# Image block: norms, involution, top-two experts, convolution and gated recurrence

A Trainium2 kernel in raw Bass, and a series of changes to it. Each change is traced through the code, then its result is given.

The kernel runs an image through one row pipeline: layer-norm statistics, a 7x7 involution, routed experts, a 3x3 convolution whose weights are composed on chip, and a gated recurrence along each row. Rows 0 to `LAG - 1` are head rows unrolled in Python; later rows run in loops on each engine, with the recurrence `LAG` rows behind. Every row is cut into `W` steps, and the tables `MAIN` and `HEAD` say at which step each piece of work is issued. `pe` fills eight PSUM banks, `dve` and `act` read them out, `pool` normalises and accumulates in SBUF, and `sp` loads and stores. All order between engines comes from counting semaphores; in the row work most thresholds are computed from the row number and the piece.

## The inputs

The reference program's inputs, by name, type and shape:

~~~text
x: float32 [4, 64, 56, 56]
L0_conv_conv1_w: float32 [16, 64]
L0_conv_bn_gamma: float32 [16]
L0_conv_bn_beta: float32 [16]
L0_conv_bn_mean: float32 [16]
L0_conv_bn_var: float32 [16]
L0_conv_conv2_w: float32 [196, 16]
L0_conv_conv2_b: float32 [196]
L0_ffn_gate_w: float32 [64, 16]
L0_ffn_gate_b: float32 [16]
L0_ffn_w1: float32 [16, 64, 128]
L0_ffn_w2: float32 [16, 64, 128]
L0_ffn_w3: float32 [16, 128, 64]
L1_conv_S1s: float32 [48, 64, 3, 3]
L1_conv_S2s: float32 [6, 72, 64]
L1_conv_U1s: float32 [6, 8, 64]
L1_conv_U2s: float32 [432, 64, 3, 3]
L1_conv_bias: float32 [64]
L1_ffn_U_i: float32 [64, 64]
L1_ffn_V_i: float32 [64, 64]
L1_ffn_b_i: float32 [64]
L1_ffn_U_f: float32 [64, 64]
L1_ffn_V_f: float32 [64, 64]
L1_ffn_b_f: float32 [64]
L1_ffn_U_c: float32 [64, 64]
L1_ffn_V_c: float32 [64, 64]
L1_ffn_b_c: float32 [64]
L1_ffn_U_o: float32 [64, 64]
L1_ffn_V_o: float32 [64, 64]
L1_ffn_b_o: float32 [64]
~~~

## The kernel

This version passes the check below. Parts that the changes do not touch are left out, as marked.

~~~python
import concourse.bass as bass
from concourse import mybir
from collections import namedtuple
from contextlib import ExitStack
F32 = mybir.dt.float32
F16 = mybir.dt.float16
I32 = mybir.dt.int32
U32 = mybir.dt.uint32
ACT = mybir.ActivationFunctionType
ALU = mybir.AluOpType
AX = mybir.AxisListType
B, C, H, W = 4, 64, 56, 56
Q = B // 2
TOK = Q * W
K7, PAD7 = 7, 3
G, GC, CR = 4, 16, 16
E, HID = 16, 128
TERMS, RANK = 6, 8
LR = TERMS * RANK
LK = 108
NK = TERMS * RANK * 9 // LK
HALF = W // 2
LN_C_EPS, LN_T_EPS, BN_EPS = 1e-6, 1e-5, 1e-5
GSCALE, WSCALE, XSCALE = 0.5, 64.0, 2.0 ** -3
O_MAX = 1.0 - 2.0 ** -24
HSCALE = 2.0 ** -14
GRID = 1.5 * 2.0 ** 13
CMHALF, CONE, CZERO, CHALF = range(4)
LEAD = 4
LAG = 6
XN_ROWS = PAD7 + H + LEAD
N3_TOP = 5
N3_ROWS = N3_TOP + H + 3
X_ROWS = H + LEAD + 1
FIRST = LEAD + 4
EG = 2
NG = E // EG
NT = K7
Places = namedtuple("Places", """MEAN MEAN_ORDER XC SQ VAR VE RSB RSC CONV1 RELU RED H1 SI H2 DB VV DBS HD W3 TAPA PA TAPD PROD CONV
LOGIT LG MAX IDX NM TANH PW GAT IXF DM DT DP DPLO DUPX X4 DUP XS OUT3 OUT2 PRE0 COPY RSE""")
def main_places():
    s = [12 + 5 * k for k in range(NG)]
    return Places(
        MEAN=(0, 1), MEAN_ORDER=(0, 1), XC=(1, 2), SQ=3, VAR=(4, 5), VE=6, RSB=(10, 11), RSC=12,
        CONV1=2, RELU=(4, 5), RED=7,
        H1=s, SI=[t + 1 for t in s], H2=[t + 1 for t in s], DB=[t + 2 for t in s], VV=[(t + 2, t + 3) for t in s],
        DBS=[t + 4 for t in s[:-1]] + [s[-1] + 3], HD=[],
        W3=[(t + 8, t + 9) for t in s[:-1]] + [(s[-1] + 5, s[-1] + 6)],
        TAPA=[t + 3 for t in s[:NT]], PA=[], TAPD=[(t + 4, t + 5) for t in s[:NT]], PROD=[(t + 4, t + 5) for t in s[:NT]],
        CONV=[2, 6, 7, 14, 19, 24, 29, 34, 39],
        LOGIT=16, LG=18, MAX=23, IDX=28, NM=24, TANH=27, PW=29,
        GAT=0, IXF=3, DM=((4, 5), (6, 8)), DT=(8, 9), DP=10, DPLO=11, DUPX=44, X4=47, DUP=54, XS=55, OUT3=54, OUT2=53,
        PRE0={51: (0, 1, 2), 52: (3, 4), 53: (5, 6), 54: (7, 8)}, COPY=None, RSE=None)
def head_places():
    s = [12 + 5 * k for k in range(NG)]
    return Places(
        MEAN=(2, 6), MEAN_ORDER=(1, 0), XC=(4, 7), SQ=8, VAR=(15, 15), VE=16, RSB=(27, 27), RSC=28,
        CONV1=0, RELU=(1, 1), RED=2,
        H1=[3] + [t + 2 for t in s[:-1]], SI=[4] + [t + 3 for t in s[:-1]], H2=[7] + [t + 3 for t in s[:-1]],
        DB=s, VV=[(t + 1, t + 1) for t in s], DBS=[], HD=[t + 3 for t in s],
        W3=[(t + 5, t + 5) for t in s],
        TAPA=[5] + [t + 4 for t in s[:NT - 1]], PA=[6] + s[1:NT], TAPD=[(t + 1, t + 1) for t in s[:NT]],
        PROD=[(t + 2, t + 2) for t in s[:NT]],
        CONV=[13, 15, 20, 25, 30, 35, 42, 45, 48],
        LOGIT=41, LG=46, MAX=47, IDX=49, NM=48, TANH=50, PW=51,
        GAT=0, IXF=0, DM=((0, 0), (0, 0)), DT=(1, 1), DP=2, DPLO=3, DUPX=50, X4=51, DUP=53, XS=54, OUT3=54, OUT2=54,
        PRE0={55: tuple(range(9))}, COPY=5, RSE=23)
OUT_FREE_AT = (13, 48)
PRODUCTS = 3 + 2 * 3
PRE1_AT = {3: (0, 1, 2, 3, 4), 6: (5, 6, 7, 8)}
SLOT = (2, 0, 1)
MAIN, HEAD = main_places(), head_places()
COMPOSE_AT = ({19: 4, 24: 4, 29: 4, 34: 4, 39: 4, 44: 4}, {14: 4, 19: 4, 24: 4, 29: 4, 34: 4, 39: 1})
SEL_AT, WMHI_AT, W3S_AT, RECHI_AT, RECNEG_AT = (29, 30), (29, 30), 31, 33, 52
CONST_AT, IDUP_AT, SELZ_AT = 30, 35, 40
WMLO_AT, WC_AT = (33, 38, 43, 48), (45, 51)
def build_program(nc, x, conv1_w, bn_gamma, bn_beta, bn_mean, bn_var, conv2_w, conv2_b, gate_w, gate_b,
                  w1, w2, w3, S1s, S2s, U1s, U2s, conv_bias, U_i, V_i, b_i, U_c, V_c, b_c, U_o, V_o, b_o, out):
    with ExitStack() as ctx:
        def sb(name, shape, dt=F32):
            return ctx.enter_context(nc.sbuf_tensor(name, shape, dt))
        def pb(name):
            return ctx.enter_context(nc.psum_tensor(name, [128, 512], F32))
        def sem(name):
            return ctx.enter_context(nc.semaphore(name))
        X = sb("X", [128, X_ROWS, Q, W])
        XN = sb("XN", [128, XN_ROWS, Q, W + 2 * PAD7])
        N3 = sb("N3", [128, N3_ROWS, Q, W + 2])
        SL = sb("SL", [128, 4, Q, W])
        XC = sb("XC", [128, 4, Q, W])
        SQ = sb("SQ", [128, 4, Q, W])
        VE = sb("VE", [TOK, 4, 2])
        RS_Y = sb("RS_Y", [TOK, 4, 2])
        RSE = sb("RSE", [TOK, 4, 2, C])
        RSB = sb("RSB", [128, 4, Q, W])
        CST = sb("CST", [128, 4])
# ... lines 97 to 108 left out
        REP = sb("REP", [33, 128])
        W2T = sb("W2T", [33, G * K7 * K7])
        BNV = sb("BNV", [CR, 4])
        BNT = sb("BNT", [CR, 4])
        BNS = sb("BNS", [CR, 2])
        BN = sb("BN", [96, 2])
        PM3 = sb("PM3", [96, 3, 2])
        PM = sb("PM", [128, 2])
        MHI = sb("MHI", [128, 1])
        MLO = sb("MLO", [128, 1])
# ... lines 119 to 122 left out
        WT = sb("WT", [128, K7 * K7, 2, G, GC], F16)
        RED = sb("RED", [128, TOK], F16)
        ACC = sb("ACC", [128, 4 * TOK])
        PD = sb("PD", [128, 4 * TOK])
        PA = sb("PA", [128, 3 * TOK])
        STG = sb("STG", [128, 2, E, HID])
        WM = sb("WM", [128, 2, 2, E, HID], F16)
        W3 = sb("W3", [128, E, C])
        GW = sb("GW", [128, 2, E])
        GB = sb("GB", [1, 2, E])
        GBB = sb("GBB", [TOK, 2, E])
        SEL = sb("SEL", [128, 2, E, HID], F16)
        DP = sb("DP", [128, TOK], F16)
        DH = sb("DH", [2 * E, TOK], F16)
        XS = sb("XS", [128, 2 * TOK], F16)
        LG = sb("LG", [TOK, 2, E])
        MX = sb("MX", [TOK, 2, 8])
        NMX = sb("NMX", [TOK, 2])
        IX = sb("IX", [TOK, 2, 8], U32)
        IXF = sb("IXF", [TOK, 2, 8])
        PT = sb("PT", [TOK, 2])
        PW = sb("PW", [TOK, 2, 2])
        DM = sb("DM", [TOK, 2, 2, E])
        IOTI = sb("IOTI", [TOK, E], I32)
        IOT = sb("IOT", [TOK, E])
        SI = sb("SI", [128, EG * 2 * TOK])
        VV = sb("VV", [128, EG * 2 * TOK])
        DBS = sb("DBS", [128, EG * 2 * TOK])
        HD = sb("HD", [128, 2, EG, 2, TOK])
# ... lines 152 to 155 left out
        WC = sb("WC", [128, 9, 128])
        CB = sb("CB", [128, 1])
        UF = sb("UF", [128, 3, C])
        UH = sb("UH", [128, 3, C], F16)
        UL = sb("UL", [128, 3, C], F16)
        UX = sb("UX", [128, 2, 3, 2, C], F16)
        BF = sb("BF", [33, 3, C])
        BH = sb("BH", [33, 3, C], F16)
        BX = sb("BX", [128, 3, 2, C], F16)
        ONEH = sb("ONEH", [128, TOK], F16)
        VF = sb("VF", [128, 3, C])
        VH = sb("VH", [128, 3, C], F16)
        VW = sb("VW", [128, 3, 2, C], F16)
        VB = sb("VB", [128, 3, 2, C], F16)
        ONE = sb("ONE", [1, TOK])
        HIST = sb("HIST", [128, W, B])
        G6 = sb("G6", [128, B, 6])
        O5 = sb("O5", [128, B, 5])
        HR = sb("HR", [128, B], F16)
        H5 = sb("H5", [128, B, 5], F16)
        OUT = sb("OUT", [128, Q, W])
        ID = sb("ID", [128, 128])
        IDUP = sb("IDUP", [128, 2, 2, 128], F16)
        MEAN = sb("MEAN", [128, 128])
        MEAN2 = sb("MEAN2", [128, 2])
        GATES = [pb(f"GATES{k}") for k in range(2)]
        CT = pb("CT")
        TAPB = pb("TAPB")
        H1B = pb("H1B")
        H2B = pb("H2B")
        DB = pb("DB")
        YB = pb("YB")
        ADD3 = CT[:, 0:12].rearrange("z (b k) -> z b k", k=3)
        CELL = CT[:, 16:28].rearrange("z (b k) -> z b k", k=3)
        TC5 = CT[:, 32:52].rearrange("z (b k) -> z b k", k=5)
        gates = [g[:, 0:HALF * B * 3].rearrange("z (k b t) -> z t b k", b=B, k=3) for g in GATES]
        REDF = TAPB[64:96, TOK:2 * TOK]
        YE, YC = YB[:, 0:TOK], YB[:, TOK:2 * TOK]
        LOGITS = YB[0:TOK, 2 * TOK:2 * TOK + 2 * E]
        DT = TAPB[0:2 * E, 0:TOK]
        X4D = GATES[0][:, 0:2 * TOK]
        def means(lstm):
            return ((H1B, H2B) if lstm else GATES)
        def variance(lstm):
            return H2B[0:TOK, 0:8] if lstm else CT[0:TOK, 128:136]
        def spread(lstm):
            return DB if lstm else GATES[1]
        def logits(lstm):
            return LOGITS if lstm else CT[0:TOK, 144:144 + 2 * E]
        def last_taps(lstm, k):
            return TAPB if lstm or k == 0 else GATES[0]
        def dispatch(lstm):
            return DT if lstm else YB[0:2 * E, 256:256 + TOK]
        def sems(names):
            return [sem(n) for n in names.split()]
        (ld_x, ld_rest, ld_w, ld_u, ld_row, ld_inv, ld_exp, set_pool, set_act, set_dve, set_pe, setup_step, mean_set, rep_set, bns_set, w2m_set, wt_set, wc_set, h_set,
         rec_scaled, rec_hi, rec_lo, rec_sub, rec_set, w3_set, wm_hi, wm_lo, lead_mean, lead_xc, lead_sq, lead_var, lead_ve, lead_rs, lead_rsb, lead_rsc, lead_xn) = sems(
            "ld_x ld_rest ld_w ld_u ld_row ld_inv ld_exp set_pool set_act set_dve set_pe setup_step mean_set rep_set bns_set w2m_set wt_set wc_set h_set "
            "rec_scaled rec_hi rec_lo rec_sub rec_set w3_set wm_hi wm_lo lead_mean lead_xc lead_sq lead_var lead_ve lead_rs lead_rsb lead_rsc lead_xn")
        (mean_done, xc_done, sq_done, var_done, ve_done, rs_step, rsb_done, rsc_done, xn_done, xn4_done, xd_step, cp_ready, cp_step) = \
            norm_sems = sems(
            "mean_done xc_done sq_done var_done ve_done rs_step rsb_done rsc_done xn_done xn4_done xd_step cp_ready cp_step")
        (conv1_done, relu_done, redlo_done, tapa_done, cpa_done, pa_done, tapd_done, prod_done, acc_step, slot1_done) = inv_sems = sems(
            "conv1_done relu_done redlo_done tapa_done cpa_done pa_done tapd_done prod_done acc_step slot1_done")
        (logit_done, gat_ready, gat_step, nm_done, tanh_done, pw_done, ixf_done, dm_done, dT_done, dp_step, dup_done,
# ... lines 221 to 232 left out
        E_SKIP, C_SKIP = 2, 4
# ... lines 234 to 237 left out
        N_X = 2 * Q
# ... lines 239 to 242 left out
        def col(v):
            return v.rearrange("(a b) -> a b", b=1)
        def row(v):
            return v.rearrange("(a b) -> a b", a=1)
        halves = [slice(64 * p, 64 * p + 64) for p in range(2)]
        REC_SCALES = ((slice(0, 1), GSCALE), (slice(1, 3), 0.5 * GSCALE))
        def x_loads(a, b):
            return [(X[64 * p:64 * p + 64, a:b, q, :], x_dram[p, :, q, a:b, :]) for p in range(2) for q in range(Q)]
# ... lines 251 to 268 left out
        def _(sp):
            sp.wait_ge(set_pool, 4)
            for dst, src in inv_loads[2:]:
                sp.dma_start(dst, src).then_inc(ld_inv, 16)
            for n, c in enumerate(counted):
                sp.sem_inc(c, 16 if c is ostored else 1 + left_out.get(c, 0))
                if n == len(counted) // 2:
                    for dst, src in inv_loads[:2]:
                        sp.dma_start(dst, src).then_inc(ld_inv, 16)
            for dst, src in row_loads:
                sp.dma_start(dst, src).then_inc(ld_row, 16)
            for dst, src in u_loads:
                sp.dma_start(dst, src).then_inc(ld_u, 16)
            for dst, src in exp_loads:
                sp.dma_start(dst, src).then_inc(ld_exp, 16)
            for dst, src in w_loads:
                sp.dma_start(dst, src).then_inc(ld_w, 16)
            for dst, src in x_loads(FIRST, H):
                sp.dma_start(dst, src).then_inc(ld_rest, 16)
            with sp.Fori(0, H) as r:
                sp.wait_ge(oadd_done, 1 + 2 * r + 2)
                for p in range(2):
                    sp.dma_start(out_v[p, :, r, :, :], OUT[64 * p:64 * p + 64, :, :]).then_inc(ostored, 16)
            sp.wait_ge(ostored, 16 + 32 * H)
        def rows(engine, a, b):
            return nc.Fori(a, b, engines=bass.OrderedEngineSet([engine.engine]), hint_back_edge=True,
                           head_slot={engine.engine: 0})
# ... lines 296 to 301 left out
        def window(row_j, i, j0, n):
            a = XN[:, row_j + i, :, j0:j0 + W]
            return bass.AP(a.tensor, a.offset, [a.ap[0], [1, n], a.ap[1], a.ap[2]])
        RSN = 3
        CPN = 4
        XDN = 4
        ACN = 2 * NT + 1
        GAT = 3
        def rsqrt_spread(pool, done, base):
            pool.tensor_tensor(RS_Y[:, :, :], VE[:, :, :], const(CMHALF, VE[:, :, :]), ALU.pow).then_inc(done, 1)
            pool.wait_ge(done, base + 1)
            for k in range(2):
# ... lines 314 to 327 left out
        def acc(k):
            return 2 * k - 1 if k else 0
        def accumulate(pool, j, k):
            a = 1 + ACN * j + acc(k)
            pool.wait_ge(pa_done, 1 + NT * j + k + 1)
            if k == 0:
                pool.wait_ge(prod_done, 1 + 2 * NT * j + 2)
            else:
                pool.wait_ge(acc_step, a)
            pool.tensor_tensor(ACC[:, 0:3 * TOK], ACC[:, 0:3 * TOK], PA[:, :], ALU.add).then_inc(acc_step, 1)
            if k:
                pool.wait_ge(prod_done, 1 + 2 * NT * j + 2 * k + 2)
                pool.wait_ge(acc_step, a + 1)
                pool.tensor_tensor(ACC[:, :], ACC[:, :], PD[:, :], ALU.add).then_inc(acc_step, 1)
        def slot1(pool, j):
# ... lines 343 to 349 left out
            pool.tensor_tensor(SL[:, 1], ACC[:, 0:TOK].rearrange("z (q w) -> z q w", q=Q), X[:, j, :, :],
                               ALU.add).then_inc(slot1_done, 1)
        def pool_head_row(pool, j):
            pre = j >= C_SKIP
# ... lines 354 to 357 left out
            pool.wait_ge(rs_step, 1 + RSN * j)
            pool.tensor_tensor(RS_Y[:, :, :], VE[:, :, :], const(CMHALF, VE[:, :, :]), ALU.pow).then_inc(rs_step, 1)
            accumulate(pool, j, 2)
            pool.tensor_copy(SL[:, 0], X[:, j + (LEAD + 1), :, :])
# ... lines 362 to 366 left out
            if j >= 2:
                pool.tensor_tensor(N3[:, j + (N3_TOP - 3), :, 1:1 + W], XC[:, 2], RSB[:, 2], ALU.mult)
            pool.tensor_tensor(XN2[:, :].rearrange("z (q w) -> z q w", q=Q), XC[:, 1], RSB[:, 1], ALU.mult).then_inc(xn_done, 1)
            if pre:
                pool.tensor_tensor(XN4[:, :].rearrange("z (q w) -> z q w", q=Q), XC[:, 3], RSB[:, 3], ALU.mult).then_inc(xn4_done, 1)
            else:
                pool.sem_inc(xn4_done, 1)
            accumulate(pool, j, 4)
            if j == 3:
                pool.wait_ge(rec_hi, 4)
                for m in range(2):
                    pool.tensor_tensor(UX[:, 1, :, m, :], UF[:, :, :], UX[:, 0, :, m, :], ALU.subtract).then_inc(rec_sub, 1)
                    pool.wait_ge(rec_sub, 2 * m + 1)
                    pool.tensor_tensor(VW[64:128, :, m, :], VF[64:128, :, :], VH[64:128, :, :], ALU.subtract).then_inc(rec_lo, 1)
                    pool.wait_ge(rec_lo, m + 1)
                    pool.tensor_tensor(BX[32:33, :, m, :], BF[32:33, :, :], BH[32:33, :, :], ALU.subtract).then_inc(rec_sub, 1)
                    pool.wait_ge(rec_sub, 2 * m + 2)
            digits = ((XD2, XN2), (XD4, XN4)) if pre else ((XD2, XN2),)
            for k, (xd, xn) in enumerate(digits):
                pool.tensor_tensor(xd[:, 0].rearrange("z (q w) -> z q w", q=Q), XC[:, 2 * k + 1], RSB[:, 2 * k + 1],
                                   ALU.mult).then_inc(xd_step, 1)
            if not pre:
                pool.sem_inc(xd_step, 1)
# ... lines 390 to 393 left out
            for xd, xn in digits:
                pool.tensor_tensor(xd[:, 1], xn[:, :], xd[:, 0], ALU.subtract).then_inc(xd_step, 1)
            if not pre:
                pool.sem_inc(xd_step, 1)
            accumulate(pool, j, 6)
            slot1(pool, j)
        def pool_row(pool, j, involution):
# ... lines 401 to 409 left out
            pool.tensor_tensor(XN2[:, :].rearrange("z (q w) -> z q w", q=Q), XC[:, 1], RSB[:, 1], ALU.mult)
            pool.tensor_tensor(N3[:, j + (N3_TOP - 3), :, 1:1 + W], XC[:, 2], RSB[:, 2], ALU.mult).then_inc(xn_done, 1)
            pool.tensor_tensor(XN4[:, :].rearrange("z (q w) -> z q w", q=Q), XC[:, 3], RSB[:, 3], ALU.mult).then_inc(xn4_done, 1)
            x = 1 + XDN * j
            for k, (xd, xn) in enumerate(((XD2, XN2), (XD4, XN4))):
                s = 2 * k + 1
                pool.tensor_tensor(xd[:, 0].rearrange("z (q w) -> z q w", q=Q), XC[:, s], RSB[:, s], ALU.mult).then_inc(xd_step, 1)
            pool.wait_ge(slot2_done, 1 + j)
            pool.wait_ge(slot3_done, 1 + j)
# ... lines 419 to 435 left out
            for xd, xn in ((XD2, XN2), (XD4, XN4)):
                pool.tensor_tensor(xd[:, 1], xn[:, :], xd[:, 0], ALU.subtract).then_inc(xd_step, 1)
            a = 1 + ACN * j
            for k in range(NG):
# ... lines 440 to 466 left out
            else:
                pool.wait_ge(cp_step, 1 + CPN * j + 4)
                pool.tensor_tensor(SL[:, 1], CST[:, CZERO:CZERO + 1].unsqueeze(1).broadcast_to([128, Q, W]),
                                   CST[:, CZERO:CZERO + 1].unsqueeze(1).broadcast_to([128, Q, W]), ALU.mult).then_inc(slot1_done, 1)
            pool.wait_ge(slot1_done, 1 + j + 1)
            out_half(pool, j, 1)
        @block.gpsimd
        def _(pool):
            pool.memset(W1C[:, :, :, :], 0.0).then_inc(set_pool, 1)
            pool.memset(W2T[:, :], 0.0).then_inc(set_pool, 1)
            pool.memset(BF[:, :, :], 0.0)
            pool.memset(GW[:, :, :], 0.0).then_inc(set_pool, 1)
            for k, v in ((CMHALF, -0.5), (CONE, 1.0), (CZERO, 0.0), (CHALF, 0.5)):
                last = pool.memset(CST[:, k:k + 1], v)
            last.then_inc(set_pool, 1)
            pool.memset(ID[:, :], 0.0).then_inc(set_pool, 1)
            pool.wait_ge(set_pool, 5)
            pool.affine_select(out=ID[:, :], in_=ID[:, :], compare_op=ALU.not_equal, fill=1.0, base=0,
                               pattern=[[-1, 128]], channel_multiplier=1).then_inc(set_pool, 1)
            pool.memset(PM3[:, :, :], 1.0).then_inc(set_pool, 1)
            pool.wait_ge(set_pool, 7)
            pool.affine_select(out=PM3[:, :, :], in_=PM3[:, :, :], compare_op=ALU.is_ge, fill=0.0, base=0,
                               pattern=[[-32, 3], [-CR, 2]], channel_multiplier=1).then_inc(set_pool, 1)
            pool.wait_ge(set_pool, 8)
            pool.affine_select(out=PM3[:, :, :], in_=PM3[:, :, :], compare_op=ALU.is_ge, fill=0.0, base=CR - 1,
                               pattern=[[32, 3], [CR, 2]], channel_multiplier=-1).then_inc(set_pool, 1)
            pool.iota(IOTI[:, :], pattern=[[1, E]], base=0, channel_multiplier=0).then_inc(set_pool, 1)
            pool.memset(SL[:, :, :, :], 0.0).then_inc(set_pool, 1)
            pool.memset(X[:, H:X_ROWS], 0.0).then_inc(set_pool, 1)
            pool.memset(IX[:, :, :], 0)
            pool.memset(PW[:, :, :], 0.0)
            for r in (RES2A, RES2, RES3A, RES3):
                last = pool.memset(r[:, :, :], 0.0)
            last.then_inc(set_pool, 1)
            for w in (0, W + 1):
                pool.memset(N3[:, :, :, w:w + 1], 0.0)
            pool.wait_ge(ld_x, 16 * N_X)
            pool.wait_ge(set_pool, 13)
            pool.tensor_copy(SL[:, 0], X[:, LEAD, :, :]).then_inc(lead_xn, 1)
            pool.wait_ge(ld_inv, 16 * len(inv_loads))
            pool.tensor_scalar(BNT[:, 0:1], BNV[:, 3:4], BN_EPS, None, ALU.add).then_inc(set_pool, 1)
            pool.memset(BNT[:, 1:2], -0.5).then_inc(set_pool, 1)
            pool.wait_ge(set_pool, 15)
            pool.tensor_tensor(BNT[:, 2:3], BNT[:, 0:1], BNT[:, 1:2], ALU.pow).then_inc(set_pool, 1)
            pool.wait_ge(lead_ve, 1)
            rsqrt_spread(pool, lead_rs, 0)
            pool.wait_ge(lead_rsc, 2)
            pool.wait_ge(set_dve, 1)
            for i in range(LEAD):
                pool.tensor_tensor(XN[:, i + PAD7, :, PAD7:PAD7 + W], XC[:, i], RSB[:, i], ALU.mult).then_inc(lead_xn, 1)
            for j in range(LAG):
                if j == 2:
                    pool.wait_ge(ld_rest, 16 * N_X)
                pool_head_row(pool, j)
            with rows(pool, LAG, H) as j:
                pool_row(pool, j, True)
            with rows(pool, H, H + LAG) as j:
                pool_row(pool, j, False)
        def act_fill(act, j, t, involution, lstm, experts, pre):
            P = MAIN if lstm else HEAD
# ... lines 527 to 556 left out
            if involution:
# ... lines 558 to 565 left out
                if lstm and t in P.TAPA:
                    k = P.TAPA.index(t)
                    act.wait_ge(tapa_done, 1 + NT * j + k + 1)
                    act.wait_ge(acc_step, 1 + ACN * j + (acc(k - 1) + 1 if k else 0))
                    act.activation(PA[:, :], TAPB[:, 0:3 * TOK], ACT.Copy).then_inc(cpa_done, 1)
            if t == P.NM:
                act.wait_ge(gat_step, 1 + GAT * j + 2)
                act.activation(NMX[:, :], MX[:, :, 1], ACT.Copy, scale=-0.5).then_inc(nm_done, 1)
            if t == P.TANH:
                act.wait_ge(nm_done, 1 + j + 1)
                for p in range(2):
                    act.activation(PT[:, p:p + 1], MX[:, p, 0:1], ACT.Tanh, scale=0.5, bias=NMX[:, p:p + 1]).then_inc(tanh_done, 1)
            if t == P.PW:
                act.wait_ge(tanh_done, 1 + 2 * j + 2)
                act.wait_ge(dm_done, 1 + 2 * j + 2)
                for m, v in ((0, 0.5), (1, -0.5)):
                    act.activation(PW[:, :, m], PT[:, :], ACT.Copy, scale=v, bias=0.5).then_inc(pw_done, 1)
            if t == P.DP:
                act.wait_ge(dT_done, 1 + j + 1)
                for dst in (DP, DH):
                    act.activation(dst[0:2 * E, :], dispatch(lstm), ACT.Copy).then_inc(dp_step, 1)
            if t == P.XS:
                act.wait_ge(dup_done, 1 + j + 1)
                act.activation(XS[:, :], H1B[:, 0:2 * TOK], ACT.Copy).then_inc(xs_done, 1)
            if pre and t == P.X4:
                act.wait_ge(dupx_done, 1 + j + 1)
                act.activation(X4S[:, :], X4D[:, :], ACT.Copy, scale=XSCALE).then_inc(x4_done, 1)
            if experts and t in P.SI:
                k = P.SI.index(t)
                act.wait_ge(h1_done, 1 + NG * j + k + 1)
                act.wait_ge(v_done, 1 + 2 * NG * j + 2 * k)
                act.activation(SI[:, :], H1B[:, 0:EG * 2 * TOK], ACT.Silu, scale=1 / WSCALE).then_inc(si_done, 1)
            if experts and lstm and t in P.DBS:
                k = P.DBS.index(t)
                act.wait_ge(db_done, 1 + NG * j + k + 1)
                act.wait_ge(hd_done, 1 + NG * j + k)
                act.activation(DBS[:, :], DB[:, 0:EG * 2 * TOK], ACT.Copy).then_inc(dbs_done, 1)
        def act_registers(act, j, t, involution):
            P = MAIN
# ... lines 605 to 628 left out
            if t in P.DBS:
                k = P.DBS.index(t)
                act.to_reg(1 + NG * j + k + 1)
                act.to_reg(1 + NG * j + k)
        def act_row(act, j, involution, lstm, experts, pre):
            for t in range(W):
                if lstm:
                    n = (j - LAG) * W + t
                    c, w = divmod(t, HALF)
                    act.wait_ge(gates_done, 1 + n + 1)
                    act.activation(G6[:, :, 2:5], gates[c][:, w, :, :], ACT.Tanh, scale=1 / GSCALE).then_inc(step_in, 1)
                    act_registers(act, j, t, involution)
                    act.wait_ge(step_in, 1 + 2 * n + 2)
# ... lines 642 to 647 left out
        def act_head_row(act, j):
            for t in range(W):
# ... lines 650 to 656 left out
                for k in range(2):
                    if j == 1 and t == WMHI_AT[k]:
                        act.wait_ge(ld_exp, 16 * len(exp_loads))
                        act.activation(WM[:, k, 0], STG[:, k], ACT.Copy, scale=WSCALE).then_inc(wm_hi, 1)
                if j == 1 and t == W3S_AT:
                    act.activation(W3[:, :, :], W3[:, :, :], ACT.Copy, scale=1.0 / WSCALE).then_inc(w3_set, 1)
                if j == 2 and t == RECHI_AT:
                    act.wait_ge(ld_w, 16 * len(w_loads))
                    for g, a in REC_SCALES:
                        act.activation(BF[:, g, :], BF[:, g, :], ACT.Copy, scale=a).then_inc(rec_scaled, 1)
                        act.activation(UF[:, g, :], UF[:, g, :], ACT.Copy, scale=a / XSCALE).then_inc(rec_scaled, 1)
                        act.activation(VF[:, g, :], VF[:, g, :], ACT.Copy, scale=0.5 / HSCALE * a).then_inc(rec_scaled, 1)
                    act.wait_ge(rec_scaled, 6)
                    act.activation(BH[:, :, :], BF[:, :, :], ACT.Copy).then_inc(rec_hi, 1)
                    act.activation(UX[:, 0, :, :, :], UF[:, :, :].unsqueeze(2).broadcast_to([128, 3, 2, C]), ACT.Copy).then_inc(rec_hi, 1)
                    act.activation(VH[64:128, :, :], VF[64:128, :, :], ACT.Copy).then_inc(rec_hi, 1)
                    act.activation(VW[0:64, :, :, :], VF[0:64, :, :].unsqueeze(2).broadcast_to([64, 3, 2, C]), ACT.Copy).then_inc(rec_hi, 1)
                    act.wait_ge(rec_hi, 4)
                    act.activation(BX[0:1, :, :, :], BH[0:1, :, :].unsqueeze(2).broadcast_to([1, 3, 2, C]), ACT.Copy)\
                        .then_inc(rec_set, 1)
                if j == 3 and t == RECNEG_AT:
                    act.wait_ge(rec_lo, 2)
                    act.activation(VB[:, :, :, :], VW[:, :, :, :], ACT.Copy, scale=HSCALE).then_inc(rec_set, 1)
        @block.scalar
        def _(act):
            for dst, src in x_loads(0, FIRST):
                act.dma_start(dst, src).then_inc(ld_x, 16)
            act.wait_ge(set_pool, 4)
            act.activation(PT[:, 0:1], CST[0:TOK, CZERO:CZERO + 1], ACT.Copy)
            act.wait_ge(lead_xc, 1)
            act.activation(SQ[:, :, :, :], XC[:, :, :, :], ACT.Square).then_inc(lead_sq, 1)
            act.wait_ge(lead_var, 1)
            act.activation(VE[:, :, :], H2B[0:TOK, 0:8].rearrange("z (s p) -> z s p", s=4), ACT.Copy, bias=LN_C_EPS)\
                .then_inc(lead_ve, 1)
            act.wait_ge(w2m_set, 1)
            for g in range(1, G):
                last = act.activation(WT[:, :, 1, g, :], W2M[:, 1, g, :].unsqueeze(2).broadcast_to([128, K7 * K7, GC]), ACT.Copy)
            last.then_inc(wt_set, 1)
            act.wait_ge(lead_rsb, 1)
            act.activation(RSB[:, :, :, :].rearrange("z s q w -> z (s q w)"), DB[:, 0:4 * TOK], ACT.Copy).then_inc(lead_rsc, 2)
            act.wait_ge(set_dve, 3)
            for j in range(LAG):
                act_head_row(act, j)
            with rows(act, LAG, H) as j:
                act_row(act, j, True, True, True, True)
            with rows(act, H, H + LAG) as j:
                act_row(act, j, False, True, True, True)
        def dve_fill(dve, j, t, involution, lstm, experts, pre):
            P = MAIN if lstm else HEAD
            for n, k in enumerate(P.MEAN_ORDER):
                if t == P.XC[n]:
                    s = slice(2 * k, 2 * k + 2)
                    dve.wait_ge(mean_done, 1 + 2 * j + n + 1)
                    dve.tensor_tensor(XC[:, s].rearrange("z s q w -> z (s q w)"), SL[:, s].rearrange("z s q w -> z (s q w)"),
                                      means(lstm)[k][:, 0:2 * TOK], ALU.subtract).then_inc(xc_done, 1)
            if involution and t == P.RED:
                dve.wait_ge(relu_done, 1 + 2 * j + 2)
# ... lines 714 to 722 left out
            if experts:
                for h in range(2):
                    if t in [v[h] for v in P.VV]:
                        k = [v[h] for v in P.VV].index(t)
                        s = slice(2 * TOK * h, 2 * TOK * (h + 1))
                        if h == 0:
                            dve.wait_ge(db_done, 1 + NG * j + k + 1)
                        dve.tensor_tensor(VV[:, s], SI[:, s], H2B[:, s], ALU.mult).then_inc(v_done, 1)
            if involution:
                for h in range(2):
                    if t in [v[h] for v in P.PROD]:
                        k = [v[h] for v in P.PROD].index(t)
                        s = slice(2 * TOK * h, 2 * TOK * (h + 1))
                        if not lstm and h == 0:
                            dve.wait_ge(acc_step, 1 + ACN * j + (acc(k - 1) + 2 if k > 1 else 0))
                        dve.wait_ge(tapd_done, 1 + 2 * NT * j + 2 * k + (h + 1 if lstm else 2))
                        dve.tensor_tensor((PD if k else ACC)[:, s].rearrange("z (k q w) -> z k q w", k=2, q=Q),
                                          TAPB[:, s].rearrange("z (k q w) -> z k q w", k=2, q=Q), window(j, k, 2 * h, 2),
                                          ALU.mult).then_inc(prod_done, 1)
            if experts and t in P.HD:
                k = P.HD.index(t)
                dve.wait_ge(v_done, 1 + 2 * NG * j + 2 * k + 2)
                dve.wait_ge(w3_done, NG * j + k)
# ... lines 746 to 754 left out
            if t == P.DPLO:
                dve.wait_ge(dp_step, 1 + 3 * j + 2)
                dve.tensor_tensor(DP[32:64, :], dispatch(lstm), DH[:, :], ALU.subtract).then_inc(dp_step, 1)
            if lstm and t == OUT_FREE_AT[0]:
                dve.wait_ge(ocopy_done, 1 + 4 * (j - LAG))
# ... lines 760 to 810 left out
        def fill_registers(dve, j, t, involution, lstm, experts):
            P = MAIN if lstm else HEAD
            if not lstm:
                return
            if t < W - 1:
                n = (j - LAG) * W + t + 1
                dve.to_reg(1 + n + 1)
                dve.to_reg(1 + 2 * n + 2)
            if t == P.GAT:
                dve.to_reg(1 + 2 * j)
                dve.to_reg(1 + j)
                dve.to_reg(1 + GAT * j)
            for n, k in enumerate(P.MEAN_ORDER):
                if t == P.XC[n]:
                    dve.to_reg(1 + 2 * j + n + 1)
            if t == P.DM[0][0] or t == P.LG:
                dve.to_reg(1 + j + 1)
            if t == P.RED:
                dve.to_reg(1 + 2 * j + 2)
            if t == P.DPLO:
                dve.to_reg(1 + 3 * j + 2)
            if t == OUT_FREE_AT[0]:
                dve.to_reg(1 + 4 * (j - LAG))
            if t == OUT_FREE_AT[1]:
                dve.to_reg(1 + 4 * (j - LAG) + 2)
            if t == P.OUT2 or t == P.OUT3:
                dve.to_reg(1 + NG * (j + 1))
            if t == P.MAX:
                dve.to_reg(1 + GAT * j + 1)
                dve.to_reg(1 + 2 * j)
            if t == P.IDX:
                dve.to_reg(1 + GAT * j + 2)
            for k in range(NG):
                if experts and t == P.VV[k][0]:
                    dve.to_reg(1 + NG * j + k + 1)
                if involution and k < NT and t in P.PROD[k]:
                    h = P.PROD[k].index(t)
                    dve.to_reg(1 + 2 * NT * j + 2 * k + h + 1)
                    dve.lower_ap(window(j, k, 2 * h, 2))
        def h_times_c(dve, t):
            dve.scalar_tensor_tensor(out=ADD3[:, :, 2], in0=HIST[:, t, :], scalar=0.5, in1=CELL[:, :, 2],
                                     op0=ALU.mult, op1=ALU.mult).then_inc(step_in, 1)
        def dve_row(dve, j, first, before, involution, lstm, experts, pre):
            for t in range(W):
                if lstm:
                    n = (j - LAG) * W + t
                    if t == 0:
                        dve.wait_ge(h_done, before)
                        h_times_c(dve, W - 1)
                    dve.wait_ge(step_in, first if t == 0 else 1 + 2 * n + 2)
                    dve.tensor_tensor_scan(CELL.rearrange("z b k -> z (b k)"), G6[:, :, :].rearrange("z b k -> z (b k)")[:, 0::2],
                                           ADD3.rearrange("z b k -> z (b k)"), 0.0, op0=ALU.mult, op1=ALU.add)\
                        .then_inc(cell_done, 1)
                    if t:
                        fill_registers(dve, j, t, involution, lstm, experts)
                    if t == W - 1:
                        dve.reg_add(first, first, 2 * W)
                        dve.reg_add(before, before, W)
                    dve.wait_ge(o1_done, 1 + n + 1)
                    dve.reciprocal(O5[:, :, 3], O5[:, :, 1]).then_inc(rec_done, 1)
                    dve.wait_ge(t_done, 1 + n + 1)
                    dve.scalar_tensor_tensor(out=HR[:, :], in0=O5[:, :, 1], scalar=HSCALE, in1=TC5[:, :, 0], op0=ALU.mult, op1=ALU.mult)\
                        .then_inc(hd1_done, 1)
                    dve.wait_ge(rec_done, 1 + n + 1)
                    dve.tensor_tensor_scan(H5[:, :, :].rearrange("z b k -> z (b k)"), O5[:, :, :].rearrange("z b k -> z (b k)"),
                                           TC5.rearrange("z b k -> z (b k)"), 0.0, op0=ALU.mult, op1=ALU.add)\
                        .then_inc(hd2_done, 1)
                    dve.tensor_tensor(HIST[:, t, :], O5[:, :, 1], TC5[:, :, 0], ALU.mult).then_inc(h_done, 1)
                    if t == 0:
                        fill_registers(dve, j, t, involution, lstm, experts)
                    if t < W - 1:
                        dve.wait_ge(h_done, 1 + n + 1)
                        h_times_c(dve, t)
                dve_fill(dve, j, t, involution, lstm, experts, pre)
        steps = [0]
        def link(dve, ins):
            steps[0] += 1
            ins.then_inc(setup_step, 1)
            dve.wait_ge(setup_step, steps[0])
        def dve_head_row(dve, j):
            for t in range(W):
# ... lines 892 to 905 left out
                for n in range(4):
                    if j == 1 and t == WMLO_AT[n]:
                        k, half = divmod(n, 2)
                        e = slice(half * E // 2, (half + 1) * E // 2)
                        dve.wait_ge(wm_hi, k + 1)
                        dve.scalar_tensor_tensor(out=WM[:, k, 1, e], in0=STG[:, k, e], scalar=WSCALE, in1=WM[:, k, 0, e],
                                                 op0=ALU.mult, op1=ALU.subtract).then_inc(wm_lo, 1)
                if j == 1 and t in WC_AT:
                    h = halves[WC_AT.index(t)]
                    dve.wait_ge(wc_set, 1)
                    dve.tensor_scalar(WC[h, 0:8, h], DB[0:64, 0:8 * C].rearrange("z (k c) -> z k c", k=8),
                                      1.0 / (2 * TERMS), None, ALU.mult)
                    dve.tensor_scalar(WC[h, 8, h], H2B[0:64, 0:C], 1.0 / (2 * TERMS), None, ALU.mult).then_inc(h_set, 1)
        @block.vector
        def _(dve):
# ... lines 921 to 929 left out
            dve.memset(XN[:, PAD7:, :, PAD7 + W:], 0.0).then_inc(set_dve, 1)
            dve.wait_ge(lead_mean, 1)
            dve.tensor_tensor(XC[:, :, :, :], X[:, 0:LEAD], H1B[:, 0:4 * TOK].rearrange("z (s q w) -> z s q w", s=4, q=Q),
                              ALU.subtract).then_inc(lead_xc, 1)
            for tile_, v in ((REP, 0.0), (PM, 1.0), (MHI, 0.0), (MLO, 0.0), (RED, 1.0), (ONE, 1.0), (DP, 0.0), (XS, 0.0)):
                link(dve, dve.memset(tile_[:], v))
# ... lines 936 to 948 left out
            link(dve, dve.tensor_tensor(BNT[:, 3:4], BNS[:, 0:1], BNV[:, 2:3], ALU.mult))
            dve.tensor_tensor(BNS[:, 1:2], BNV[:, 1:2], BNT[:, 3:4], ALU.subtract).then_inc(bns_set, 1)
            dve.wait_ge(set_pe, 1)
            link(dve, dve.tensor_copy(W2HI[:, :], YB[:, 0:G * K7 * K7]))
# ... lines 953 to 1004 left out
        def expert_in(pe, bank, which, k):
            for m in range(EG):
                for part in range(2):
                    last = pe.matmul(bank[:, m * 2 * TOK:(m + 1) * 2 * TOK], WM[:, which, part, EG * k + m, :], XS[:, :],
                                     start=(m == 0 and part == 0), stop=(part == 1), skip_group_check=True)
            return last
# ... lines 1011 to 1021 left out
        def pe_fill(pe, j, t, involution, lstm, experts, pre):
            P = MAIN if lstm else HEAD
            for n, k in enumerate(P.MEAN_ORDER):
                if t == P.MEAN[n]:
                    if n == 0:
                        pe.wait_ge(xs_done, 1 + j)
                        if not lstm:
                            pe.wait_ge(xn4_done, 1 + j)
                            pe.wait_ge(sq_done, 1 + j)
                    if k == 0 and not lstm:
                        pe.wait_ge(slot1_done, 1 + j)
                        pe.wait_ge(x4_done, 1 + j)
                    if k == 1:
# ... lines 1035 to 1099 left out
                        last.then_inc(pre1_done, 1)
            if experts and t in P.H1:
                k = P.H1.index(t)
                pe.wait_ge(si_done, 1 + NG * j + k)
                if k == 0 and lstm:
                    pe.wait_ge(xc_done, 1 + 2 * j + 2)
                expert_in(pe, H1B, 0, k).then_inc(h1_done, 1)
            if involution and lstm and t in [v[1] for v in P.TAPD]:
                k = [v[1] for v in P.TAPD].index(t)
                pe.wait_ge(prod_done, 1 + 2 * NT * j + 2 * k + 1)
                taps(pe, TAPB, k, 0, 3, 4).then_inc(tapd_done, 1)
            if experts and t in P.H2:
                k = P.H2.index(t)
# ... lines 1113 to 1188 left out
        def pe_registers(pe, j, t, involution):
            P = MAIN
            if t == P.MEAN[0]:
                pe.wait_ge(slot1_done, 1 + j)
                pe.wait_ge(xn4_done, 1 + j)
                pe.wait_ge(sq_done, 1 + j)
# ... lines 1195 to 1235 left out
            if t == P.DUPX or t == P.DUP:
                pe.to_reg(1 + 4 * j + 4)
        def pe_row(pe, j, involution, lstm, experts, pre):
            for t in range(W):
                if lstm:
# ... lines 1241 to 1263 left out
        def pe_head_row(pe, j):
            n = sum(COMPOSE_AT[0].values()) if j else 0
            if j == E_SKIP:
                pe.wait_ge(wm_lo, 4)
                pe.wait_ge(w3_set, 1)
                pe.wait_ge(set_act, 3)
                pe.wait_ge(h_set, 2)
            if j == C_SKIP:
                pe.wait_ge(rec_set, 1)
                pe.wait_ge(rec_sub, 4)
            for t in range(W):
                if j == 0 and t == HEAD.DUP:
                    pe.wait_ge(set_dve, 4)
                pe_fill(pe, j, t, True, False, j >= E_SKIP, j >= C_SKIP)
                if j < 2 and t in COMPOSE_AT[j]:
                    if n == 0:
# ... lines 1280 to 1285 left out
        def _(pe):
            pe.wait_ge(mean_set, 1)
            pe.wait_ge(ld_x, 16 * N_X)
            pe.matmul(H1B[:, 0:4 * TOK], MEAN[:, :], X[:, 0:LEAD].rearrange("z s q w -> z (s q w)"), start=True, stop=True)\
                .then_inc(lead_mean, 1)
            pe.wait_ge(lead_sq, 1)
            variances(pe, variance(True), 0, LEAD).then_inc(lead_var, 1)
            pe.wait_ge(rep_set, 1)
            pe.wait_ge(ld_inv, 16 * len(inv_loads))
            pe.matmul(YB[:, 0:G * K7 * K7], REP[:, :], W2T[:, :], start=True, stop=True, skip_group_check=True).then_inc(set_pe, 1)
            pe.wait_ge(set_pool, 6)
            pe.wait_ge(lead_rs, RSN)
            spread_rs(pe, spread(True), 0, LEAD).then_inc(lead_rsb, 1)
            pe.wait_ge(bns_set, 1)
            pe.matmul(TAPB[0:96, 256:258], REP[0:CR, 0:96], BNS[:, :], start=True, stop=True, skip_group_check=True)
            pe.wait_ge(ld_row, 16 * len(row_loads))
            pe.matmul(TAPB[0:TOK, 300:300 + 2 * E], ONE[0:1, 0:TOK], GB[0:1, :, :].rearrange("z p e -> z (p e)"), start=True,
                      stop=True, skip_group_check=True).then_inc(set_pe, 1)
            pe.wait_ge(set_dve, 3)
            pe.wait_ge(lead_xc, 1)
            pe.wait_ge(lead_xn, 1 + LEAD)
            pe.wait_ge(wt_set, 1)
            for j in range(LAG):
                pe_head_row(pe, j)
            with rows(pe, LAG, H) as j:
                pe_row(pe, j, True, True, True, True)
            with rows(pe, H, H + LAG) as j:
                pe_row(pe, j, False, True, True, True)
_INS = ["x", "L0_conv_conv1_w", "L0_conv_bn_gamma", "L0_conv_bn_beta", "L0_conv_bn_mean", "L0_conv_bn_var",
# ... lines 1315 to 1318 left out
def kernel(**inputs):
# ... lines 1320 to 1325 left out
    for name in _INS:
        a = _np.ascontiguousarray(inputs[name])
        arrays[f"in_{name}_dram"] = a
        args.append(nc.dram_tensor(f"in_{name}_dram", a.shape, _mybir.dt.from_np(a.dtype), kind="ExternalInput").ap())
    args.append(nc.dram_tensor("out_0_dram", (B, C, H, W), F32, kind="ExternalOutput").ap())
# ... lines 1331 to 1334 left out
~~~

## The check

Each version is built for the chip and then run in the instruction-level simulator with its race detector on. The run must end, and the outputs must be finite and agree with the reference within bounds. A version can fail by a data race (a PSUM bank conflict among them), a semaphore race, a deadlock, NaN or inf, wrong values, a read of memory that it has not written, or a refusal by the build. The simulator fills memory that was never written with NaN and refuses most reads of bytes that still belong to an earlier tile.

## Change 1, to the kernel above

~~~diff
--- before.py
+++ after.py
@@ -1269,8 +1269,7 @@
                 pe.wait_ge(set_act, 3)
                 pe.wait_ge(h_set, 2)
             if j == C_SKIP:
-                pe.wait_ge(rec_set, 1)
-                pe.wait_ge(rec_sub, 4)
+                pe.wait_ge(rec_set, 2)
             for t in range(W):
                 if j == 0 and t == HEAD.DUP:
                     pe.wait_ge(set_dve, 4)
~~~

At row `C_SKIP`, the tensor engine's waits for `rec_set` at 1 and `rec_sub` at 4 are replaced by one wait for `rec_set` at 2. Two things are to be checked: whether the last `BX[32:33, :, m, :]` write on `pool` is ordered before the first matmul that reads `BX`, and whether `rec_set` reaches 2 without needing work that `pe` issues after this wait.

In `pool_head_row` at `j == 3`, each `VW[64:128, :, m, :]` write raises `rec_lo`, and the `UX` and `BX` writes raise `rec_sub`. `BX` with `m == 1` is issued after `rec_lo` has reached 2, so `rec_set` at 2 does not cover it. The loop closes with `pool.wait_ge(rec_sub, 2 * m + 2)`, which is 4; such a wait on completion is what the Trainium skill's GPSIMD Engine Reference asks for. `slot1(pool, j)` follows in that row. In row 4 `pe_fill` waits at step 6 for `slot1_done` at `1 + j`, 5, which is row 3's increment. The biases enter with the gate prefill, at `PRE0={55: tuple(range(9))}`, so the order holds.

`rec_set` is raised by `BX[0:1]` in row 2 and by `VB` at step 52 of row 3, two in all. `VB` needs `rec_lo` at 2, which `pool` supplies in row 3 behind `accumulate(pool, j, 4)`, fed by products of that row. `pe` also waits at step 2 of row 4 for `xs_done` at 5, raised by `XS` at step 54 of row 3, behind `VB`. No row 4 matmul is needed to reach 2.

Verdict: it passes the check.

Result: the version passed the check.

## Change 2, to the kernel above

~~~diff
--- before.py
+++ after.py
@@ -54,13 +54,13 @@
 def head_places():
     s = [12 + 5 * k for k in range(NG)]
     return Places(
-        MEAN=(2, 6), MEAN_ORDER=(1, 0), XC=(4, 7), SQ=8, VAR=(15, 15), VE=16, RSB=(27, 27), RSC=28,
+        MEAN=(9, 11), MEAN_ORDER=(1, 0), XC=(10, 12), SQ=13, VAR=(15, 15), VE=16, RSB=(27, 27), RSC=28,
         CONV1=0, RELU=(1, 1), RED=2,
         H1=[3] + [t + 2 for t in s[:-1]], SI=[4] + [t + 3 for t in s[:-1]], H2=[7] + [t + 3 for t in s[:-1]],
-        DB=s, VV=[(t + 1, t + 1) for t in s], DBS=[], HD=[t + 3 for t in s],
+        DB=[8] + s[1:], VV=[(9, 9)] + [(t + 1, t + 1) for t in s[1:]], DBS=[], HD=[11] + [t + 3 for t in s[1:]],
         W3=[(t + 5, t + 5) for t in s],
-        TAPA=[5] + [t + 4 for t in s[:NT - 1]], PA=[6] + s[1:NT], TAPD=[(t + 1, t + 1) for t in s[:NT]],
-        PROD=[(t + 2, t + 2) for t in s[:NT]],
+        TAPA=[5] + [t + 4 for t in s[:NT - 1]], PA=[6] + s[1:NT], TAPD=[(8, 8)] + [(t + 1, t + 1) for t in s[1:NT]],
+        PROD=[(9, 9)] + [(t + 2, t + 2) for t in s[1:NT]],
         CONV=[13, 15, 20, 25, 30, 35, 42, 45, 48],
         LOGIT=41, LG=46, MAX=47, IDX=49, NM=48, TANH=50, PW=51,
         GAT=0, IXF=0, DM=((0, 0), (0, 0)), DT=(1, 1), DP=2, DPLO=3, DUPX=50, X4=51, DUP=53, XS=54, OUT3=54, OUT2=54,
@@ -736,6 +736,8 @@
                         if not lstm and h == 0:
                             dve.wait_ge(acc_step, 1 + ACN * j + (acc(k - 1) + 2 if k > 1 else 0))
                         dve.wait_ge(tapd_done, 1 + 2 * NT * j + 2 * k + (h + 1 if lstm else 2))
+                        if k == 0 and h == 0 and not lstm:
+                            dve.wait_ge(slot1_done, 1 + j)
                         dve.tensor_tensor((PD if k else ACC)[:, s].rearrange("z (k q w) -> z k q w", k=2, q=Q),
                                           TAPB[:, s].rearrange("z (k q w) -> z k q w", k=2, q=Q), window(j, k, 2 * h, 2),
                                           ALU.mult).then_inc(prod_done, 1)
@@ -1103,6 +1105,8 @@
                 pe.wait_ge(si_done, 1 + NG * j + k)
                 if k == 0 and lstm:
                     pe.wait_ge(xc_done, 1 + 2 * j + 2)
+                if k == 0 and not lstm:
+                    pe.wait_ge(xs_done, 1 + j)
                 expert_in(pe, H1B, 0, k).then_inc(h1_done, 1)
             if involution and lstm and t in [v[1] for v in P.TAPD]:
                 k = [v[1] for v in P.TAPD].index(t)
~~~

The change moves the head rows' mean, centring, square and first expert and tap places to other steps, and adds a `slot1_done` and an `xs_done` wait. Two things are to be checked: whether each PSUM bank used at the moved places is read out before its next writer, and whether the added waits order `ACC` and `H1B` reuse without closing a cycle of waits.

`MEAN_ORDER=(1, 0)` sends the first mean to `GATES[1]`: written at step 9, read by `XC` at 10, next taken by the spread at 27. `GATES[0]` is written at 11, read at 12 and taken by the taps of `k` 1 at 16. `TAPB` goes through `TAPA`, `PA`, `TAPD`, `PROD` at 5, 6, 8, 9. `DB` is written at 8 and read by `HD` at 11, before its next writer at 17; `H2B` is written at 7 and read by `VV` at 9, before 15. Each bank keeps its former sequence of writers and readers, and the thresholds count pieces of work, not steps.

`pe`'s `xs_done` wait for the mean moves from step 2 to 9, behind `H1` at 3; the new wait at `1 + j` covers the previous row's `XS` activation, which reads `H1B`. Its `slot1_done` wait moves from 6 to 11, behind `PROD` at 9; the new wait on `dve` covers the read of `ACC[:, 0:TOK]`. The first needs `XS` at step 54 of row `j - 1`, the second `pool`'s end of that row, whose last product is at step 44. Neither needs a step of row `j`, so no cycle closes.

Verdict: it passes the check.

Result: the version passed the check.

## Change 3, on top of change 1

~~~diff
--- before.py
+++ after.py
@@ -73,7 +73,7 @@
 COMPOSE_AT = ({19: 4, 24: 4, 29: 4, 34: 4, 39: 4, 44: 4}, {14: 4, 19: 4, 24: 4, 29: 4, 34: 4, 39: 1})
 SEL_AT, WMHI_AT, W3S_AT, RECHI_AT, RECNEG_AT = (29, 30), (29, 30), 31, 33, 52
 CONST_AT, IDUP_AT, SELZ_AT = 30, 35, 40
-WMLO_AT, WC_AT = (33, 38, 43, 48), (45, 51)
+WMLO_AT, RECLO_AT, WC_AT = (33, 38, 43, 48), (14, 19, 24, 29, 34, 39), (45, 51)
 def build_program(nc, x, conv1_w, bn_gamma, bn_beta, bn_mean, bn_var, conv2_w, conv2_b, gate_w, gate_b,
                   w1, w2, w3, S1s, S2s, U1s, U2s, conv_bias, U_i, V_i, b_i, U_c, V_c, b_c, U_o, V_o, b_o, out):
     with ExitStack() as ctx:
@@ -372,15 +372,6 @@
             else:
                 pool.sem_inc(xn4_done, 1)
             accumulate(pool, j, 4)
-            if j == 3:
-                pool.wait_ge(rec_hi, 4)
-                for m in range(2):
-                    pool.tensor_tensor(UX[:, 1, :, m, :], UF[:, :, :], UX[:, 0, :, m, :], ALU.subtract).then_inc(rec_sub, 1)
-                    pool.wait_ge(rec_sub, 2 * m + 1)
-                    pool.tensor_tensor(VW[64:128, :, m, :], VF[64:128, :, :], VH[64:128, :, :], ALU.subtract).then_inc(rec_lo, 1)
-                    pool.wait_ge(rec_lo, m + 1)
-                    pool.tensor_tensor(BX[32:33, :, m, :], BF[32:33, :, :], BH[32:33, :, :], ALU.subtract).then_inc(rec_sub, 1)
-                    pool.wait_ge(rec_sub, 2 * m + 2)
             digits = ((XD2, XN2), (XD4, XN4)) if pre else ((XD2, XN2),)
             for k, (xd, xn) in enumerate(digits):
                 pool.tensor_tensor(xd[:, 0].rearrange("z (q w) -> z q w", q=Q), XC[:, 2 * k + 1], RSB[:, 2 * k + 1],
@@ -663,19 +654,18 @@
                 if j == 2 and t == RECHI_AT:
                     act.wait_ge(ld_w, 16 * len(w_loads))
                     for g, a in REC_SCALES:
-                        act.activation(BF[:, g, :], BF[:, g, :], ACT.Copy, scale=a).then_inc(rec_scaled, 1)
-                        act.activation(UF[:, g, :], UF[:, g, :], ACT.Copy, scale=a / XSCALE).then_inc(rec_scaled, 1)
-                        act.activation(VF[:, g, :], VF[:, g, :], ACT.Copy, scale=0.5 / HSCALE * a).then_inc(rec_scaled, 1)
-                    act.wait_ge(rec_scaled, 6)
-                    act.activation(BH[:, :, :], BF[:, :, :], ACT.Copy).then_inc(rec_hi, 1)
-                    act.activation(UX[:, 0, :, :, :], UF[:, :, :].unsqueeze(2).broadcast_to([128, 3, 2, C]), ACT.Copy).then_inc(rec_hi, 1)
-                    act.activation(VH[64:128, :, :], VF[64:128, :, :], ACT.Copy).then_inc(rec_hi, 1)
-                    act.activation(VW[0:64, :, :, :], VF[0:64, :, :].unsqueeze(2).broadcast_to([64, 3, 2, C]), ACT.Copy).then_inc(rec_hi, 1)
-                    act.wait_ge(rec_hi, 4)
+                        n = g.stop - g.start
+                        act.activation(BH[:, g, :], BF[:, g, :], ACT.Copy, scale=a).then_inc(rec_hi, 1)
+                        act.activation(UX[:, 0, g, :, :], UF[:, g, :].unsqueeze(2).broadcast_to([128, n, 2, C]), ACT.Copy,
+                                       scale=a / XSCALE).then_inc(rec_hi, 1)
+                        act.activation(VH[64:128, g, :], VF[64:128, g, :], ACT.Copy, scale=0.5 / HSCALE * a).then_inc(rec_hi, 1)
+                        act.activation(VW[0:64, g, :, :], VF[0:64, g, :].unsqueeze(2).broadcast_to([64, n, 2, C]), ACT.Copy,
+                                       scale=0.5 / HSCALE * a).then_inc(rec_hi, 1)
+                    act.wait_ge(rec_hi, 8)
                     act.activation(BX[0:1, :, :, :], BH[0:1, :, :].unsqueeze(2).broadcast_to([1, 3, 2, C]), ACT.Copy)\
                         .then_inc(rec_set, 1)
                 if j == 3 and t == RECNEG_AT:
-                    act.wait_ge(rec_lo, 2)
+                    act.wait_ge(rec_lo, 6)
                     act.activation(VB[:, :, :, :], VW[:, :, :, :], ACT.Copy, scale=HSCALE).then_inc(rec_set, 1)
         @block.scalar
         def _(act):
@@ -861,8 +851,7 @@
                     dve.tensor_tensor_scan(CELL.rearrange("z b k -> z (b k)"), G6[:, :, :].rearrange("z b k -> z (b k)")[:, 0::2],
                                            ADD3.rearrange("z b k -> z (b k)"), 0.0, op0=ALU.mult, op1=ALU.add)\
                         .then_inc(cell_done, 1)
-                    if t:
-                        fill_registers(dve, j, t, involution, lstm, experts)
+                    fill_registers(dve, j, t, involution, lstm, experts)
                     if t == W - 1:
                         dve.reg_add(first, first, 2 * W)
                         dve.reg_add(before, before, W)
@@ -876,8 +865,6 @@
                                            TC5.rearrange("z b k -> z (b k)"), 0.0, op0=ALU.mult, op1=ALU.add)\
                         .then_inc(hd2_done, 1)
                     dve.tensor_tensor(HIST[:, t, :], O5[:, :, 1], TC5[:, :, 0], ALU.mult).then_inc(h_done, 1)
-                    if t == 0:
-                        fill_registers(dve, j, t, involution, lstm, experts)
                     if t < W - 1:
                         dve.wait_ge(h_done, 1 + n + 1)
                         h_times_c(dve, t)
@@ -910,6 +897,21 @@
                         dve.wait_ge(wm_hi, k + 1)
                         dve.scalar_tensor_tensor(out=WM[:, k, 1, e], in0=STG[:, k, e], scalar=WSCALE, in1=WM[:, k, 0, e],
                                                  op0=ALU.mult, op1=ALU.subtract).then_inc(wm_lo, 1)
+                if j == 3 and t in RECLO_AT:
+                    n, part = divmod(RECLO_AT.index(t), 3)
+                    g, a = REC_SCALES[n]
+                    dve.wait_ge(rec_hi, 8)
+                    for m in range(2):
+                        if part == 0:
+                            last = dve.scalar_tensor_tensor(out=UX[:, 1, g, m, :], in0=UF[:, g, :], scalar=a / XSCALE,
+                                                            in1=UX[:, 0, g, m, :], op0=ALU.mult, op1=ALU.subtract)
+                        elif part == 1:
+                            last = dve.scalar_tensor_tensor(out=BX[32:33, g, m, :], in0=BF[32:33, g, :], scalar=a,
+                                                            in1=BH[32:33, g, :], op0=ALU.mult, op1=ALU.subtract)
+                        else:
+                            last = dve.scalar_tensor_tensor(out=VW[64:128, g, m, :], in0=VF[64:128, g, :], scalar=0.5 / HSCALE * a,
+                                                            in1=VH[64:128, g, :], op0=ALU.mult, op1=ALU.subtract)
+                    last.then_inc(rec_lo, 1)
                 if j == 1 and t in WC_AT:
                     h = halves[WC_AT.index(t)]
                     dve.wait_ge(wc_set, 1)
~~~

The low-part subtractions move from `pool` to `dve`, the scaling is folded into the instructions that split the weights, and `fill_registers` runs at one place for every `t`. Two things are to be checked: whether `rec_lo` at 6 implies that both `m` copies of `UX`, `BX` and `VW` are written, and whether `fill_registers` at `t == 0` leaves every later register value right.

`RECLO_AT` has six steps, and `divmod(RECLO_AT.index(t), 3)` pairs both entries of `REC_SCALES` with `UX`, `BX` and `VW`. The slices 0:1 and 1:3 cover all three gates. Each step issues `m` 0 and then `m` 1, and `last.then_inc(rec_lo, 1)` hangs on `m` 1. By the Trainium skill's PSUM — Partial Sum Buffer, VectorE's queue is strict FIFO and an increment on an engine instruction fires on its completion, so six increments stand behind all twelve writes. `dve` reads the high parts after `rec_hi` at 8, and two groups of four activations supply 8 in row 2. `VB` waits for 6 and raises `rec_set` to 2, so `pe` at row `C_SKIP` stands behind every low part. The folded scales, such as 4 and 2 for `UF`, are powers of two, so the remainders are unchanged.

Every value in `fill_registers` is an expression in `j` and `t`, such as `1 + n + 1`. At `t == 0` it now runs after the waits on `before` and `first`, and it writes neither; their `reg_add` stays at `t == W - 1`. No wait receives a different threshold.

Verdict: it passes the check.

Result: the version passed the check.

## Change 4, on top of change 1

~~~diff
--- before.py
+++ after.py
@@ -1269,7 +1269,7 @@
                 pe.wait_ge(set_act, 3)
                 pe.wait_ge(h_set, 2)
             if j == C_SKIP:
-                pe.wait_ge(rec_set, 2)
+                pe.wait_ge(rec_set, 3)
             for t in range(W):
                 if j == 0 and t == HEAD.DUP:
                     pe.wait_ge(set_dve, 4)
~~~

The tensor engine's wait at row `C_SKIP` asks for `rec_set` at 3 instead of 2. Two things are to be checked: whether three increments of `rec_set` are issued, counting those on the `BX[0:1]` and `VB` activations, and whether all of them can be issued before `pe` has started row `C_SKIP`.

`rec_set` is raised at two printed places, both in `act_head_row`. The `BX[0:1, :, :, :]` activation runs once, under `j == 2 and t == RECHI_AT`, and the `VB` activation once, under `j == 3 and t == RECNEG_AT`. Neither sits in a loop over gates or halves. The version it starts from asks for exactly these two; three are never issued.

Both can run before row `C_SKIP`, which is 4: `BX[0:1]` needs `rec_hi` at 4 from row 2, and `VB` needs `rec_lo` at 2 from `pool`'s row 3. So the count reaches 2 and stays there, while `pe` is parked at the head of row 4.

The stop then spreads. The first convolution of row 4, `CONV1=0`, is behind the wait, so `act` gets no input for `RELU` at step 1. `dve` at `RED`, step 2, asks `relu_done` for 11 and has 9. `pool` in `accumulate(pool, 4, 0)` asks `pa_done` for 30, which needs `pe`'s taps of step 5. `sp` waits for `oadd_done` from rows that `pool` never reaches. No engine can move.

Verdict: it deadlocks.

Result: the version deadlocked.

~~~text
DeadlockException: Deadlock detected!
simulate(): machine quiescent with 8 timeline(s) still parked — deadlock:
  The program has branches, so an instruction said to be still to come may never run.
  Core 0: PE is stuck at I-7250 (EventSemaphore, just before kernel.py:1044): rec_set (Sem123) is 2 and must be >= 3. Everything found on this core that adds to it has run; ACT I-1470 (Activation, kernel.py:679) is the last in program order.
  Core 0: DVE is stuck at I-3869 (TensorScalarPtr, kernel.py:714): relu_done (Sem150) is 9 and must be >= 11. ACT I-1475 (Activation, kernel.py:561) would add 1, but comes 1 instruction after I-1474, where ACT is stuck; 5 more instructions would add to it.
[cut]
~~~

## Change 5, on top of change 2

~~~diff
--- before.py
+++ after.py
@@ -1105,8 +1105,6 @@
                 pe.wait_ge(si_done, 1 + NG * j + k)
                 if k == 0 and lstm:
                     pe.wait_ge(xc_done, 1 + 2 * j + 2)
-                if k == 0 and not lstm:
-                    pe.wait_ge(xs_done, 1 + j)
                 expert_in(pe, H1B, 0, k).then_inc(h1_done, 1)
             if involution and lstm and t in [v[1] for v in P.TAPD]:
                 k = [v[1] for v in P.TAPD].index(t)
~~~

The change removes the head rows' `xs_done` wait in front of the first `expert_in` on `H1B`. Two things are to be checked: whether another wait orders the previous row's `XS` activation before the matmuls that read `XS`, and whether that activation's read of `H1B` is finished before `expert_in` overwrites the bank.

The `XS` activation sits at `XS=54`, near the end of `act`'s row. The first row with experts is `E_SKIP`, 2, where `H1` begins at step 3. What stands in front of `expert_in` there is `si_done` at `1 + NG * j + k`, 17, and no `SI` has run by then, so that count is start value and orders nothing. The waits at the head of row 2 are on `wm_lo`, `w3_set`, `set_act` and `h_set`; the latest printed producer, `h_set`, is `dve`'s at step 51 of row 1, which does not wait for `act`'s step 54. The `xs_done` wait in the `MEAN` branch is at step 9, after the matmul. So `expert_in` reads `XS[:, :]` with row 1's write of it still unordered.

The same activation reads `H1B[:, 0:2 * TOK]`, and the first matmul of `expert_in` writes those columns. `xs_done` marks that read as finished, and no wait left in front of the matmul asks for it, so this order is missing too. Both faults lie in one matmul; it reads its operand before it writes its output, so the conflict on `XS` is met first.

Verdict: it fails with a data race.

Result: the version failed with a data race.

~~~text
RaceCondition: Single-core race (core 0)
READ(XS) without proper synchronization with prior op WRITE(XS) which is Activation instruction #58, but this READ is only synchronized with Activation instructions through #57.
Prior Instruction I-1328 : ACT Activation wait:S[dup_done]>=3 out=[dt.float16@XS_set:[[224, 128], [1, 224]]] in=[dt.float32@H1B_set:[[512, 128], [1, 224]], 0, 1, 0] func=ActivationFunctionType.Copy  update:S[xs_done]++1
Current Instruction I-6720 :  PE Matmult wait:S[si_done]>=17 out=[dt.float32@H1B_set:[[512, 128], [1, 224]]] in=[dt.float16@XS_set:[[224, 128], [1, 224]], dt.float16@WM_set:[[8192, 128], [1, 128]]] start_tensor_calc=True stop_tensor_calc=False tile_size=(128, 128) tile_position=(0, 0) 
~~~
